# A change to a kernel

A Trainium2 kernel in raw Bass. Each change is traced through the code before it is run; then its result is given, and at the end why.

## The inputs

The reference program's inputs, by name, type and shape:

~~~text
x: float32 [16, 512, 128]
adj: int32 [16, 512, 512]
L0_gnn_W: float32 [128, 128]
L0_gnn_a: float32 [1, 256]
L1_gnn_W: float32 [128, 128]
L1_gnn_a: float32 [256, 1]
L2_gnn_W_w: float32 [128, 128]
L2_gnn_W_b: float32 [128]
L2_gnn_ai_w: float32 [1, 128]
L2_gnn_ai_b: float32 [1]
L2_gnn_aj_w: float32 [1, 128]
L2_gnn_aj_b: float32 [1]
L3_gnn_adj: float32 [1]
L3_gnn_weight: float32 [4, 128, 128]
L3_gnn_bias: float32 [128]
~~~

## The kernel

This version passes the check below. Parts that the changes do not touch are left out, as marked.

~~~python
from contextlib import ExitStack
import concourse.bass as bass
from concourse import mybir
F32 = mybir.dt.float32
BF16 = mybir.dt.bfloat16
I32 = mybir.dt.int32
ALU = mybir.AluOpType
ACT = mybir.ActivationFunctionType
AX = mybir.AxisListType
P = 128
G = 16
N = 512
D = 128
C = N // P
REL = 4
EPS = 1e-5
SLOPE = 0.2
R_MAX = 5.5e34
TINY = 1e-37
LAYERS = 3
S1, S2, DEG = 129, 130, 131
FIRST, ALL_STEPS = -4, 2 + G * (LAYERS + 1)
LAST_ATTENTION, ATTENTION_END = G * LAYERS - 4, G * LAYERS + 2
R_EIGHTY, EXPONENT, BIAS, Z, RZ = range(5)
class Item:
    def __init__(self, l, g, r):
        self.l, self.g, self.r, self.b = l, g, r % 4, r % 2
        self.done = g + (G * l + 1)
        self.of_layer = g + 1
def item(n):
    return Item(n // G, n % G, n % G) if n >= 0 else None
def build(nc, x, adj, adj_rows, w_in, w_out, a_in, b2, ab2, w3, b3, out):
    ctx = ExitStack()
    with ctx:
        def sb(name, shape, dt=F32):
            return ctx.enter_context(nc.sbuf_tensor(name, shape, dt))
        def pb(name, shape, dt=F32):
            return ctx.enter_context(nc.psum_tensor(name, shape, dt))
        sems = {}
        def sem(name):
            if name not in sems:
                sems[name] = ctx.enter_context(nc.semaphore(name))
            return sems[name]
        X = sb("X", [P, G, C, D])
        MT = sb("MT", [P, G, C, N], BF16)
# ... lines 46 to 52 left out
        x_sum = sb("x_sum", [P, 2])
        hx = sb("hx", [P, 4, C, 132])
        h_mean = sb("h_mean", [P, 2, D])
        h_scaled = sb("h_scaled", [P, 2, C, D])
        smax_own = sb("smax_own", [P, 2])
        smax = sb("smax", [P, 2])
        shifts = sb("shifts", [P, 2, 3])
        factors_raw = sb("factors_raw", [P, 2, 3, C])
        factors = sb("factors", [P, 2, 3, C])
        neg_d = sb("neg_d", [P, 2, C])
        q_rows = sb("q_rows", [P, 2, N])
        edge = sb("edge", [P, C, N])
        PT = sb("PT", [P, 2, C, N])
        col_tmp = sb("col_tmp", [P, 2, 5, C])
        col_full = sb("col_full", [P, G, C])
# ... lines 68 to 78 left out
        neg_mean = sb("neg_mean", [P, 2, C])
        offset = sb("offset", [P, 2, C])
        elu_low_arg = sb("elu_low_arg", [P, C, D])
        centered = sb("centered", [P, C, D])
# ... lines 83 to 105 left out
        b2_ab = sb("b2_ab", [P, 2])
        shift_add = sb("shift_add", [P, LAYERS, 3])
# ... lines 108 to 110 left out
        rows_ps = pb("rows_ps", [P, N])
        o_ps = [pb(f"o_ps{b}", [P, C, 256]) for b in range(2)]
# ... lines 113 to 115 left out
        def pipeline(slot, begin, end, items):
            for n in range(begin, end):
                slot(lambda k, n=n: item(n + k) if n + k < items else None, n)
        def last_layers(attention_slot, relation_slot):
            def slot(at, n):
                if n < ATTENTION_END:
                    attention_slot(lambda k: at(k) if at(k) and at(k).l < LAYERS else None, n)
                relation_slot(lambda k: at(k) if at(k) and at(k).l == LAYERS else None, n)
            return slot
        def halves(it):
            return it.of_layer + (G if it.l == 2 else 0)
        def landed(it):
            return 16 * (it.g // 4 + 1)
        def settle(eng):
            eng.wait_ge(sem("ready"), 1)
        def not_binary(eng):
            eng.wait_ge(sem("flag"), 1)
            return eng.value_load(flag_int[0:1, 0:1], min_val=0, max_val=1) > 0
        @block.sync
        def _(sp):
            def load(it):
                if it.g >= 2:
                    sp.wait_ge(sem("mask"), it.of_layer - 2)
                    sp.wait_ge(sem("flag_sum"), it.of_layer - 2)
                sp.dma_start(adj_in[:, it.b, :, :], adj[it.g, :, :, :]).then_inc(sem(f"adj_in{it.r}"), 16)
            def load_x(it):
                sp.dma_start(X[:, it.g, :, :], x[it.g, :, :, :]).then_inc(sem(f"x_in{it.r}"), 16)
# ... lines 143 to 164 left out
        W_IN = 16 * 6
        @block.gpsimd
        def _(pool):
# ... lines 168 to 175 left out
            def mean(it):
# ... lines 177 to 179 left out
                elif it.g >= 2:
                    pool.wait_ge(sem("residual"), it.done - 2)
                pool.wait_ge(sem("h_mean"), halves(it))
                if it.l == 0:
                    pool.wait_ge(sem("empty_row"), it.of_layer)
                pool.tensor_tensor(mean_term[:, it.b, :, :],
                                   h_mean[:, it.b, :].unsqueeze(1).broadcast_to([P, C, D]),
                                   empty_row[:, it.g, :].unsqueeze(2).broadcast_to([P, C, D]),
                                   ALU.mult).then_inc(sem("mean_raw"), 1)
                if it.l == 2:
                    pool.wait_ge(sem("mean_raw"), halves(it))
                    pool.tensor_tensor(mean_term[:, it.b, :, :], mean_term[:, it.b, :, :],
                                       bias2_less_one[:, :].unsqueeze(1).broadcast_to([P, C, D]),
                                       ALU.add).then_inc(sem("mean_term"), 1)
            def add_residual(it):
                if it.g >= 2:
                    pool.wait_ge(sem("y_sum"), it.done - 2)
                pool.wait_ge(sem(f"x_in{it.r}"), landed(it))
                pool.wait_ge(sem("mean_raw"), it.done)
                pool.tensor_tensor(residual[:, it.b, :, :], X[:, it.g, :, :], mean_term[:, it.b, :, :],
                                   ALU.add).then_inc(sem("residual"), 1)
            def scale_h(it):
                pool.wait_ge(sem("rz_col"), it.of_layer)
                pool.wait_ge(sem("att"), it.done - 2)
                pool.tensor_tensor(h_scaled[:, it.b, :, :], hx[:, it.r, :, 1:1 + D],
                                   col_tmp[:, it.b, RZ, :].unsqueeze(2).broadcast_to([P, C, D]),
                                   ALU.mult).then_inc(sem("h_scaled"), 1)
            def find_rstd(it):
                pool.wait_ge(sem("mean_var"), it.done)
                pool.tensor_tensor(var_eps[:, it.b, :], mean_var[:, it.b, :, 1], eps_tile[:], ALU.add)\
                    .then_inc(sem("var_eps"), 1)
                pool.wait_ge(sem("var_eps"), it.done)
                pool.tensor_tensor(rstd[:, it.b, :], var_eps[:, it.b, :], neg_half[:], ALU.pow)\
                    .then_inc(sem("rstd"), 1)
            def find_offset(it):
                pool.tensor_tensor(neg_mean[:, it.b, :], mean_var[:, it.b, :, 0], minus_one[:], ALU.mult)\
                    .then_inc(sem("neg_mean"), 1)
                pool.wait_ge(sem("rstd"), it.done)
                pool.wait_ge(sem("neg_mean"), it.of_layer)
                pool.tensor_tensor(offset[:, it.b, :], neg_mean[:, it.b, :], rstd[:, it.b, :], ALU.mult)\
                    .then_inc(sem("offset"), 1)
            def normalize(it):
                if it.l > 0 or it.g >= 1:
                    pool.wait_ge(sem("x_new"), it.done - 1)
                pool.tensor_tensor(centered[:, :, :], y[:, it.b, :, :],
                                   mean_var[:, it.b, :, 0].unsqueeze(2).broadcast_to([P, C, D]),
                                   ALU.subtract).then_inc(sem("centered"), 1)
                pool.wait_ge(sem("centered"), it.done)
                pool.wait_ge(sem("rstd"), it.done)
                pool.tensor_tensor(X[:, it.g, :, :], centered[:, :, :],
                                   rstd[:, it.b, :].unsqueeze(2).broadcast_to([P, C, D]),
                                   ALU.mult).then_inc(sem("x_new"), 1)
            def elu_low(it):
                pool.wait_ge(sem("elu_exp"), it.done - G)
                pool.tensor_tensor(elu_exp[:, :, :], elu_exp[:, :, :], X[:, it.g, :, :], ALU.add)\
                    .then_inc(sem("elu_low"), 1)
                if it.l == 1:
                    pool.wait_ge(sem("elu_high"), it.of_layer)
                    pool.wait_ge(sem("elu_low"), it.of_layer)
                    pool.tensor_tensor(y[:, it.b, :, :], elu_high[:, :, :], elu_exp[:, :, :], ALU.add)\
                        .then_inc(sem("y_sum"), 1)
            def attention_slot(at, n):
                if at(-1) and at(-1).l == 1:
                    elu_low(at(-1))
                if at(1) and at(1).l != 1:
                    mean(at(1))
                if at(-1) and at(-1).l == 2:
                    elu_low(at(-1))
                if at(-2) and at(-2).l == 2:
                    find_rstd(at(-2))
                if at(-2):
                    normalize(at(-2))
                if at(-1) and at(-1).l != 2:
                    find_rstd(at(-1))
                if at(1) and at(1).l == 0:
                    add_residual(at(1))
                if at(1) and at(1).l == 1:
                    scale_h(at(1))
            def relation_slot(at, n):
                if at(1):
                    it = at(1)
                    pool.wait_ge(sem("y_sum"), it.done - 2)
                    pool.tensor_tensor(residual[:, it.b, :, :], X[:, it.g, :, :],
                                       bias3[:, :].unsqueeze(1).broadcast_to([P, C, D]),
                                       ALU.add).then_inc(sem("residual"), 1)
                if at(-1):
                    find_rstd(at(-1))
                    find_offset(at(-1))
            pipeline(attention_slot, FIRST, LAST_ATTENTION, G * LAYERS)
            pool.wait_ge(sem("w_late"), 32)
            with pool.If(not_binary(pool)):
                pipeline(attention_slot, LAST_ATTENTION, ATTENTION_END, G * LAYERS)
                with pool.Fori(0, G) as g:
                    pool.wait_ge(sem("x_new"), g + (G * 2 + 1))
                    pool.wait_ge(sem("rel_x_new"), g + 1)
                    pool.tensor_copy(x_cur[:, :, :], X[:, g, :, :]).then_inc(sem("rel_x_cur"), 1)
                    pool.tensor_tensor(residual[:, 0, :, :], X[:, g, :, :],
                                       bias3[:, :].unsqueeze(1).broadcast_to([P, C, D]),
                                       ALU.add).then_inc(sem("rel_residual"), 1)
                    pool.wait_ge(sem("rel_mean_var"), g + 1)
                    pool.tensor_tensor(neg_mean[:, 0, :], mean_var[:, 0, :, 0], minus_one[:], ALU.mult)\
# ... lines 281 to 293 left out
        def _(pe):
# ... lines 295 to 302 left out
            def transpose_x(rows):
                for c in range(C):
                    last = pe.transpose(xT_ps[:, c * P:(c + 1) * P], rows[:, c, :], ident[:])
                return last
            def next_transpose(it):
                if it.l > 0 or it.g >= 1:
                    pe.wait_ge(sem("xT"), it.done - 1)
                if it.l == 0:
                    pe.wait_ge(sem(f"x_in{it.r}"), landed(it))
                else:
                    pe.wait_ge(sem("x_new"), it.done - G)
                transpose_x(X[:, it.g, :, :]).then_inc(sem("xT_ps"), 1)
            def project(it):
# ... lines 316 to 318 left out
                        pe.wait_ge(sem("hx"), it.done - 1)
# ... lines 320 to 323 left out
                    pe.wait_ge(sem("hx"), it.done - 1)
# ... lines 325 to 337 left out
                if it.l == 0:
                    for ic in range(C):
                        for jc in range(C):
                            last = pe.matmul(h_ps[:, ic, 130:131], MT[:, it.g, jc, ic * P:(ic + 1) * P],
                                             ones_bf[:, 0:1], start=(jc == 0), stop=(jc == C - 1))
                last.then_inc(sem("h_ps"), 1)
            def spread_max(it):
                pe.wait_ge(sem("smax_own"), it.done)
                pe.transpose(smax_ps, smax_own[:, it.b:it.b + 1].broadcast_to([P, P]), ident[:])\
                    .then_inc(sem("smax_ps"), 1)
            def spread_rows(it):
                if it.l == 1:
                    pe.wait_ge(sem("hx"), it.done)
                else:
                    pe.wait_ge(sem("factors"), halves(it))
                if it.l > 0 or it.g >= 1:
                    pe.wait_ge(sem("edge"), (it.done - 1) * C)
                for c in range(C):
                    col = hx[:, it.r, c, S1:S1 + 1] if it.l == 1 else factors[:, it.b, 0, c:c + 1]
                    last = pe.transpose(rows_ps[:, c * P:(c + 1) * P], col.broadcast_to([P, P]), ident[:])
                last.then_inc(sem("rows_ps"), 1)
            def attend(it):
                pe.wait_ge(sem("PT"), it.done * C)
                if it.l == 1:
                    pe.wait_ge(sem("h_scaled"), it.of_layer)
                for ic in range(C):
                    for jc in range(C):
                        lhsT = PT[:, it.b, jc, ic * P:(ic + 1) * P]
                        if it.l == 1:
                            last = pe.matmul(o_ps[it.b][:, ic, 1:1 + D], lhsT, h_scaled[:, it.b, jc, :],
                                             start=(jc == 0), stop=(jc == C - 1))
                        else:
                            last = pe.matmul(o_ps[it.b][:, ic, 0:1 + D], lhsT, hx[:, it.r, jc, 0:1 + D],
                                             start=(jc == 0), stop=(jc == C - 1))
                last.then_inc(sem("att"), 1)
            def attention_slot(at, n):
                if at(1):
                    spread_rows(at(1))
                if at(2):
                    spread_max(at(2))
                if n == G - 2:
                    pe.wait_ge(sem("flag_own"), 1)
                    pe.wait_ge(sem("xT"), at(3).done)
                    pe.transpose(xT_ps[:, 0:P], flag_own[:, 0:1].broadcast_to([P, P]), ident[:])\
                        .then_inc(sem("flag_ps"), 1)
                    pe.wait_ge(sem("flag_max"), 1)
                if at(4):
                    next_transpose(at(4))
                if at(3):
                    project(at(3))
                if at(0):
                    attend(at(0))
            def relate(o, g, r, first, final):
                for ic in range(C):
                    for jc in range(C):
                        for part in range(3):
                            last = pe.matmul(o[:, ic, 1:1 + D], MT[:, g, jc, ic * P:(ic + 1) * P],
                                             split[:, r, part, jc, :], start=(first and jc == 0 and part == 0),
                                             stop=(final and jc == C - 1 and part == 2),
                                             skip_group_check=not (first and final))
                return last
            def relation_slot(at, n):
                if at(4):
                    next_transpose(at(4))
                if at(3):
                    project(at(3))
                if at(0):
                    it = at(0)
                    pe.wait_ge(sem("split"), it.of_layer)
                    if it.g < 2:
                        pe.wait_ge(sem("y_lin"), G - 1 + it.g)
                    else:
                        pe.wait_ge(sem("y_sum"), it.done - 2)
                    relate(o_ps[it.b], it.g, it.r, True, True).then_inc(sem("att"), 1)
# ... lines 412 to 432 left out
        def _(act):
# ... lines 434 to 444 left out
            def take_xT(it):
                act.wait_ge(sem("xT_ps"), it.done)
                if it.l > 0 or it.g >= 2:
                    act.wait_ge(sem("h_ps"), it.done - 2)
                extra = dict(accum_out=x_sum[:, it.b:it.b + 1]) if it.l in (0, 2) else {}
                act.activation(xT[:, it.b, :], xT_ps[:], ACT.Copy, **extra).then_inc(sem("xT"), 1)
            def take_h(it):
                act.wait_ge(sem("h_ps"), it.done)
                if it.l == LAYERS:
                    act.copy(split[:, it.r, 0, :, :], h_ps[:, :, 0:D]).then_inc(sem("split_hi"), 1)
                    return
                if it.l in (0, 2):
                    if it.l > 0 or it.g >= 2:
                        act.wait_ge(sem("mean_raw"), halves(it) - 2)
                    act.activation(h_mean[:, it.b, :].rearrange("p (e d) -> p e d", e=2), h_mean_ps, ACT.Copy,
                                   scale=1.0 / N).then_inc(sem("h_mean"), 1)
                width = 131 if it.l == 0 else 130
                act.copy(hx[:, it.r, :, 1:1 + width], h_ps[:, :, 0:width]).then_inc(sem("hx"), 1)
            def node_factors(it):
                act.wait_ge(sem("shifts"), halves(it))
                for f, (s, scale) in enumerate(((S1, 1 - SLOPE), (S2, 1.0), (S2, SLOPE))):
                    last = act.activation(factors_raw[:, it.b, f, :], hx[:, it.r, :, s], ACT.Exp,
                                          scale=scale, bias=shifts[:, it.b, f:f + 1])
                last.then_inc(sem("factors_raw"), 1)
            def take_rows(it):
                act.wait_ge(sem("rows_ps"), it.done)
                if it.g >= 1:
                    act.wait_ge(sem("edge_lin"), (it.of_layer - 1) * C)
                act.copy(q_rows[:, 0, :], rows_ps[:])
                act.activation(q_rows[:, 1, :], rows_ps[:], ACT.Copy, scale=SLOPE).then_inc(sem("rows_taken"), 1)
            def edges(it, cs):
                if cs[0] == 0:
                    if it.l == 1:
                        act.wait_ge(sem("col_bias"), it.of_layer)
                    else:
                        act.wait_ge(sem("rows_ps"), it.done)
                        act.wait_ge(sem("neg_d"), halves(it))
                for c in cs:
                    if it.l == 1:
                        act.wait_ge(sem("edge_lin"), (it.of_layer - 1) * C + (c + 1))
                        act.activation(edge[:, c, :], edge[:, c, :], ACT.Exp, bias=col_tmp[:, it.b, BIAS, c:c + 1],
                                       scale=col_full[:, it.g, c:c + 1]).then_inc(sem("edge"), 1)
                    else:
                        if it.l > 0 or it.g >= 1:
                            act.wait_ge(sem("PT"), (it.done - 2) * C + (c + 1))
                        act.activation(edge[:, c, :], rows_ps[:], ACT.Relu, bias=neg_d[:, it.b, c:c + 1],
                                       scale=factors[:, it.b, 1, c:c + 1]).then_inc(sem("edge"), 1)
            def elu(it):
                if it.l > 1 or it.g >= 1:
                    act.wait_ge(sem("elu_exp"), it.done - (G + 1))
                if it.l == 1:
                    act.wait_ge(sem("att"), it.done)
                    lin_ps = o_ps[it.b][:, :, 1:1 + D]
                    act.activation(elu_low_arg[:, :, :], lin_ps, ACT.Relu, scale=-1.0)\
                        .then_inc(sem("elu_low_arg"), 1)
                    act.wait_ge(sem("y_sum"), it.done - 1)
                    act.activation(elu_high[:, :, :], lin_ps, ACT.Relu).then_inc(sem("elu_high_raw"), 1)
                else:
                    act.wait_ge(sem("y_lin"), it.of_layer)
                    act.activation(elu_low_arg[:, :, :], lin[:, it.b, :, :], ACT.Relu, scale=-1.0,
                                   bias=minus_one[:, 0:1]).then_inc(sem("elu_low_arg"), 1)
                    act.wait_ge(sem("y_sum"), it.done - 1)
                act.wait_ge(sem("elu_low_arg"), it.done - G)
                act.activation(elu_exp[:, :, :], elu_low_arg[:, :, :], ACT.Exp, scale=-1.0)\
                    .then_inc(sem("elu_exp"), 1)
                if it.l == 1:
                    act.wait_ge(sem("elu_high_raw"), it.of_layer)
                    act.activation(elu_high[:, :, :], elu_high[:, :, :], ACT.Identity, bias=minus_one[:, 0:1])\
                        .then_inc(sem("elu_high"), 1)
            def normalize(b, g, offset_sem, done, name):
                act.wait_ge(offset_sem, done)
                for c in range(C):
                    last = act.activation(X[:, g, c, :], y[:, b, c, :], ACT.Identity, bias=offset[:, b, c:c + 1],
                                          scale=rstd[:, b, c:c + 1])
                last.then_inc(sem(name), 1)
            def flag(it):
                act.wait_ge(sem(f"adj_in{it.r}"), landed(it))
                if it.g >= 1:
                    act.wait_ge(sem("flag_sum"), it.of_layer - 1)
                act.activation(square_out[:, :], adj_in[:, it.b, :, :].rearrange("p c i -> p (c i)"), ACT.Square,
                               bias=minus_half[:, 0:1], accum_out=flag_sum[:, it.g, :])\
                    .then_inc(sem("flag_sum"), 1)
            def attention_slot(at, n):
                if at(1) and at(1).l == 1:
                    take_rows(at(1))
                if at(-1) and at(-1).l == 1:
                    elu(at(-1))
                if at(1):
                    edges(at(1), (0, 1))
                if at(2) and at(2).l in (0, 2):
                    node_factors(at(2))
                if at(-1) and at(-1).l == 2:
                    elu(at(-1))
                if at(1):
                    edges(at(1), (2, 3))
                if at(3):
                    take_h(at(3))
                if at(4):
                    take_xT(at(4))
                if at(4) and at(4).l == 0:
                    flag(at(4))
            def relation_slot(at, n):
                if at(4):
                    take_xT(at(4))
                if at(3):
                    take_h(at(3))
                if at(-2):
                    it = at(-2)
                    if n == G * LAYERS + 2:
                        act.wait_ge(sem("x_new"), G * LAYERS)
                    normalize(it.b, it.g, sem("offset"), it.of_layer, "x_new")
                    act.wait_ge(sem("x_new"), it.done)
                    act.dma_start(out[it.g, :, :, :], X[:, it.g, :, :]).then_inc(sem("out"), 16)
                if at(3):
                    it = at(3)
                    act.wait_ge(sem("split_rest"), it.of_layer)
                    act.copy(split[:, it.r, 1, :, :], rest[:, :, :]).then_inc(sem("split_mid"), 1)
# ... lines 562 to 577 left out
        def _(dve):
            dve.memset(minus_half[:], -0.5)
            dve.memset(ones_bf[:], 1.0).then_inc(sem("ready"), 1)
            dve.memset(shift_add[:], 0.0)
            for f, value in enumerate((1 - SLOPE, -1.0, -SLOPE, -SLOPE, -1.0)):
                dve.memset(shift_k[:, f:f + 1], value)
            dve.memset(hx[:, :, :, 0:1], 1.0).then_inc(sem("ones"), 1)
            dve.wait_ge(sem("wa"), 1)
            dve.tensor_scalar(bias2_less_one[:, :], bias2[:, :], -1.0, None, ALU.add)
            dve.tensor_tensor(b2_ab[:, :], b2_a[:, :], ab2_sb[:, :], ALU.add).then_inc(sem("b2_ab"), 1)
            dve.wait_ge(sem("b2_ab"), 1)
            dve.wait_ge(sem("ones"), 1)
            dve.tensor_scalar(shift_add[:, 2, 0:1], b2_ab[:, 0:1], b2_ab[:, 1:2], 1 - SLOPE, ALU.add,
                              ALU.mult).then_inc(sem("shift_add"), 1)
            dve.wait_ge(sem("shift_add"), 1)
            def mask(it):
                dve.wait_ge(sem(f"adj_in{it.r}"), landed(it))
                dve.tensor_scalar(MT[:, it.g, :, :], adj_in[:, it.b, :, :], 0, None, ALU.not_equal)\
                    .then_inc(sem("mask"), 1)
            def own_max(it):
                dve.wait_ge(sem("hx"), it.done)
                if it.l == 0:
                    dve.tensor_scalar(empty_row[:, it.g, :], hx[:, it.r, :, DEG], 0.0, None, ALU.is_equal)\
                        .then_inc(sem("empty_row"), 1)
                if it.l == 1:
                    dve.tensor_scalar(col_tmp[:, it.b, R_EIGHTY, :], hx[:, it.r, :, S2], 1 - SLOPE, None,
                                      ALU.mult).then_inc(sem("r_eighty"), 1)
                s = S1 if it.l == 1 else S2
                dve.tensor_reduce(smax_own[:, it.b:it.b + 1], hx[:, it.r, :, s], AX.X, ALU.max)\
                    .then_inc(sem("smax_own"), 1)
            def take_max(it):
                dve.wait_ge(sem("smax_ps"), it.done)
                dve.tensor_reduce(smax[:, it.b:it.b + 1], smax_ps, AX.XY, ALU.max).then_inc(sem("smax"), 1)
            def node_shifts(it):
                dve.wait_ge(sem("smax"), it.done)
                if it.l in (0, 2):
                    dve.scalar_tensor_tensor(out=shifts[:, it.b, :], in0=shift_k[:, 0:3],
                                             scalar=smax[:, it.b:it.b + 1], in1=shift_add[:, it.l, :],
                                             op0=ALU.mult, op1=ALU.add).then_inc(sem("shifts"), 1)
                else:
                    dve.scalar_tensor_tensor(out=shifts[:, it.b, 0:2], in0=shift_k[:, 3:5],
                                             scalar=smax[:, it.b:it.b + 1], in1=shift_add[:, 1, 0:2],
                                             op0=ALU.mult, op1=ALU.add).then_inc(sem("col_shifts"), 1)
            def exponents(it):
                t = col_tmp[:, it.b, :, :]
                dve.wait_ge(sem("col_shifts"), it.of_layer)
                dve.wait_ge(sem("r_eighty"), it.of_layer)
                dve.scalar_tensor_tensor(out=t[:, EXPONENT, :], in0=t[:, R_EIGHTY, :],
                                         scalar=shifts[:, it.b, 0:1],
                                         in1=shifts[:, it.b, 1:2].broadcast_to([P, C]),
                                         op0=ALU.add, op1=ALU.min).then_inc(sem("exponent"), 1)
            def node_factors(it):
                dve.wait_ge(sem("factors_raw"), halves(it))
                dve.tensor_scalar(factors[:, it.b, :, :], factors_raw[:, it.b, :, :], R_MAX, TINY, ALU.min,
                                  ALU.max).then_inc(sem("factors"), 1)
                dve.tensor_scalar(neg_d[:, it.b, :], factors_raw[:, it.b, 2, :], -1.0, -TINY, ALU.mult, ALU.min)\
                    .then_inc(sem("neg_d"), 1)
            def column_terms(it):
                t = col_tmp[:, it.b, :, :]
                dve.wait_ge(sem("exponent"), it.of_layer)
                dve.tensor_tensor(t[:, BIAS, :], t[:, EXPONENT, :], col_full[:, it.g, :], ALU.mult)\
                    .then_inc(sem("col_bias"), 1)
                dve.wait_ge(sem("rows_taken"), it.of_layer)
                for c in range(C):
                    dve.scalar_tensor_tensor(out=edge[:, c, :], in0=q_rows[:, 1, :], scalar=t[:, R_EIGHTY, c:c + 1],
                                             in1=q_rows[:, 0, :], op0=ALU.subtract, op1=ALU.max)\
                        .then_inc(sem("edge_lin"), 1)
            def weights(it, cs):
                if cs[0] == 0 and (it.l > 0 or it.g >= 2):
                    dve.wait_ge(sem("att"), it.done - 2)
                for c in cs:
                    dve.wait_ge(sem("edge"), (it.done - 1) * C + (c + 1))
                    m = MT[:, it.g, c, :]
                    if it.l == 1:
                        dve.scalar_tensor_tensor(out=PT[:, it.b, c, :], in0=m, scalar=empty_col[:, it.g, c:c + 1],
                                                 in1=edge[:, c, :], op0=ALU.max, op1=ALU.mult,
                                                 accum_out=col_tmp[:, it.b, Z, c:c + 1]).then_inc(sem("PT"), 1)
                    else:
                        extra = dict(accum_out=col_sum[:, it.b, c:c + 1]) if it.l == 0 else {}
                        dve.scalar_tensor_tensor(out=PT[:, it.b, c, :], in0=edge[:, c, :],
                                                 scalar=factors[:, it.b, 2, c:c + 1], in1=m, op0=ALU.add,
                                                 op1=ALU.mult, **extra).then_inc(sem("PT"), 1)
            def find_empty_columns(it):
                dve.wait_ge(sem("PT"), it.done * C)
                dve.tensor_scalar(empty_col[:, it.g, :], col_sum[:, it.b, :], 0.0, None, ALU.is_equal)\
                    .then_inc(sem("empty_col"), 1)
            def column_sums(it):
                dve.wait_ge(sem("PT"), it.done * C)
                z = col_tmp[:, it.b, Z, :]
                dve.tensor_scalar(z, z, TINY, None, ALU.max).then_inc(sem("z_col"), 1)
            def column_factors(it):
                dve.wait_ge(sem("z_col"), it.of_layer)
                dve.reciprocal(col_tmp[:, it.b, RZ, :], col_tmp[:, it.b, Z, :]).then_inc(sem("rz_col"), 1)
            def row_sums(it):
                dve.wait_ge(sem("att"), it.done)
                dve.tensor_scalar(z_row[:, it.b, :], o_ps[it.b][:, :, 0], TINY, None, ALU.max)\
                    .then_inc(sem("z_row"), 1)
            def row_factors(it):
                dve.wait_ge(sem("z_row"), halves(it))
                dve.reciprocal(rz_row[:, it.b, :], z_row[:, it.b, :]).then_inc(sem("rz_row"), 1)
            def take_out(it):
                o = o_ps[it.b]
                if it.l not in (0, 2):
                    dve.wait_ge(sem("att"), it.done)
                if it.l == 2:
                    dve.wait_ge(sem("y_sum"), it.done - 2)
                elif it.l > 0 or it.g >= 2:
                    dve.wait_ge(sem("x_new"), it.done - 2)
# ... lines 686 to 701 left out
            def add_elu(it):
                dve.wait_ge(sem("elu_low"), it.done - G)
                dve.wait_ge(sem("x_new"), it.done - 2)
                dve.scalar_tensor_tensor(out=y[:, it.b, :, :], in0=lin[:, it.b, :, :], scalar=-1.0,
                                         in1=elu_exp[:, :, :], op0=ALU.max, op1=ALU.add).then_inc(sem("y_sum"), 1)
            def moments(b, y_sem, stats_sem, done):
                dve.wait_ge(y_sem, done)
                for c in range(C):
                    last = dve.bn_stats(stats[:, c, :], y[:, b, c, :])
                last.then_inc(stats_sem, 1)
            def mean_and_variance(b, stats_sem, done, name):
                settle(dve)
                dve.wait_ge(stats_sem, done)
                for c in range(C):
                    last = dve.bn_aggr(mean_var[:, b, c, :], stats[:, c, :])
                last.then_inc(sem(name), 1)
            def finish(it):
                if it.l > 0 or it.g >= 1:
                    dve.wait_ge(sem("mean_var"), it.done - 1)
                moments(it.b, sem("y_sum"), sem("stats"), it.done)
            def aggregate(it):
                mean_and_variance(it.b, sem("stats"), it.done, "mean_var")
# ... lines 724 to 746 left out
            def attention_slot(at, n):
                if n == G - 1:
                    with dve.If(not_binary(dve)):
                        rebuild_masks()
                    dve.wait_ge(sem("empty_col"), G)
                    dve.tensor_scalar(col_full[:, :, :], empty_col[:, :, :], -1.0, 1.0, ALU.mult, ALU.add)\
                        .then_inc(sem("col_full"), 1)
                    dve.wait_ge(sem("col_full"), 1)
                if at(-1) and at(-1).l in (0, 2):
                    row_sums(at(-1))
                if at(2):
                    take_max(at(2))
                if at(-1) and at(-1).l in (0, 2):
                    row_factors(at(-1))
                if at(2):
                    node_shifts(at(2))
                if at(1) and at(1).l == 1:
                    column_terms(at(1))
                if at(2) and at(2).l == 1:
                    exponents(at(2))
                if at(-1) and at(-1).l != 1:
                    take_out(at(-1))
                if at(-2) and at(-2).l == 2:
                    add_elu(at(-2))
                    finish(at(-2))
                if at(1):
                    weights(at(1), (0, 1))
                if at(4) and at(4).l == 0:
                    mask(at(4))
                if at(2) and at(2).l in (0, 2):
                    node_factors(at(2))
                if at(-2) and at(-2).l == 2:
                    aggregate(at(-2))
                if at(-1) and at(-1).l != 2:
                    finish(at(-1))
                if at(1):
                    weights(at(1), (2, 3))
                if at(3):
                    own_max(at(3))
                if at(1) and at(1).l == 1:
                    column_sums(at(1))
                if at(-1) and at(-1).l != 2:
                    aggregate(at(-1))
                if at(1) and at(1).l == 0:
                    find_empty_columns(at(1))
                if at(1) and at(1).l == 1:
                    column_factors(at(1))
                if n == G - 3:
                    dve.wait_ge(sem("flag_sum"), G)
                    dve.tensor_reduce(flag_own[:, 0:1], flag_sum[:, :, 0], AX.X, ALU.max).then_inc(sem("flag_own"), 1)
                    dve.wait_ge(sem("flag_ps"), 1)
                    dve.tensor_reduce(flag_own[:, 1:2], xT_ps[:, 0:P], AX.X, ALU.max).then_inc(sem("flag_max"), 1)
                    dve.wait_ge(sem("flag_max"), 1)
                    dve.tensor_scalar(flag_int[:, :], flag_own[:, 1:2], 0.25 * C * N, None, ALU.is_gt)\
                        .then_inc(sem("flag"), 1)
            def relation_slot(at, n):
                if at(3):
                    it = at(3)
                    dve.wait_ge(sem("split_hi"), it.of_layer)
                    if it.g >= 1:
                        dve.wait_ge(sem("split"), it.of_layer - 1)
                    dve.tensor_tensor(rest[:, :, :], h_ps[:, :, 0:D], split[:, it.r, 0, :, :], ALU.subtract)\
                        .then_inc(sem("split_rest"), 1)
                if at(-1):
                    take_out(at(-1))
                    finish(at(-1))
                    aggregate(at(-1))
                if at(3):
                    dve.wait_ge(sem("split_mid"), it.of_layer)
                    dve.tensor_tensor(split[:, it.r, 2, :, :], rest[:, :, :], split[:, it.r, 1, :, :], ALU.subtract)\
                        .then_inc(sem("split"), 1)
# ... lines 818 to 849 left out
def kernel(x, adj, L0_gnn_W, L0_gnn_a, L1_gnn_W, L1_gnn_a, L2_gnn_W_w, L2_gnn_W_b, L2_gnn_ai_w, L2_gnn_ai_b,
# ... lines 851 to 870 left out
    args = [nc.dram_tensor(name, a.shape, mybir.dt.from_np(a.dtype), kind="ExternalInput").ap()
            for name, a in arrays.items()]
    out = nc.dram_tensor("out", (G, P, C, D), F32, kind="ExternalOutput").ap()
# ... lines 874 to 877 left out
~~~

## The check

Each version is built for the chip and then run in the instruction-level simulator with its race detector on. The run must end, and the outputs must be finite and agree with the reference within bounds. A version can fail by a data race, a semaphore race, a deadlock, NaN or inf, wrong values, a read of memory that it has not written, or a refusal by the build. The simulator fills memory that was never written with NaN and refuses most reads of bytes that still belong to an earlier tile.

## Change 1, to the kernel above

~~~diff
--- before.py
+++ after.py
@@ -15,12 +15,12 @@
 REL = 4
 EPS = 1e-5
 SLOPE = 0.2
-R_MAX = 5.5e34
+FLOOR = 1e-30
 TINY = 1e-37
 LAYERS = 3
 S1, S2, DEG = 129, 130, 131
 FIRST, ALL_STEPS = -4, 2 + G * (LAYERS + 1)
-LAST_ATTENTION, ATTENTION_END = G * LAYERS - 4, G * LAYERS + 2
+LAST_ATTENTION, ATTENTION_END = G * LAYERS - 4, G * LAYERS + 3
 R_EIGHTY, EXPONENT, BIAS, Z, RZ = range(5)
 class Item:
     def __init__(self, l, g, r):
@@ -53,13 +53,12 @@
         x_sum = sb("x_sum", [P, 2])
         hx = sb("hx", [P, 4, C, 132])
         h_mean = sb("h_mean", [P, 2, D])
-        h_scaled = sb("h_scaled", [P, 2, C, D])
+        h_scaled = sb("h_scaled", [P, 2, C, 132])
         smax_own = sb("smax_own", [P, 2])
         smax = sb("smax", [P, 2])
         shifts = sb("shifts", [P, 2, 3])
         factors_raw = sb("factors_raw", [P, 2, 3, C])
         factors = sb("factors", [P, 2, 3, C])
-        neg_d = sb("neg_d", [P, 2, C])
         q_rows = sb("q_rows", [P, 2, N])
         edge = sb("edge", [P, C, N])
         PT = sb("PT", [P, 2, C, N])
@@ -199,10 +198,16 @@
                 pool.tensor_tensor(residual[:, it.b, :, :], X[:, it.g, :, :], mean_term[:, it.b, :, :],
                                    ALU.add).then_inc(sem("residual"), 1)
             def scale_h(it):
-                pool.wait_ge(sem("rz_col"), it.of_layer)
-                pool.wait_ge(sem("att"), it.done - 2)
-                pool.tensor_tensor(h_scaled[:, it.b, :, :], hx[:, it.r, :, 1:1 + D],
-                                   col_tmp[:, it.b, RZ, :].unsqueeze(2).broadcast_to([P, C, D]),
+                if it.l == 1:
+                    pool.wait_ge(sem("rz_col"), it.of_layer)
+                    by, first = col_tmp[:, it.b, RZ, :], 1
+                else:
+                    pool.wait_ge(sem("factors"), halves(it))
+                    by, first = factors[:, it.b, 2, :], 0
+                if it.l > 0 or it.g >= 2:
+                    pool.wait_ge(sem("att"), it.done - 2)
+                pool.tensor_tensor(h_scaled[:, it.b, :, first:1 + D], hx[:, it.r, :, first:1 + D],
+                                   by.unsqueeze(2).broadcast_to([P, C, 1 + D - first]),
                                    ALU.mult).then_inc(sem("h_scaled"), 1)
             def find_rstd(it):
                 pool.wait_ge(sem("mean_var"), it.done)
@@ -212,19 +217,19 @@
                 pool.tensor_tensor(rstd[:, it.b, :], var_eps[:, it.b, :], neg_half[:], ALU.pow)\
                     .then_inc(sem("rstd"), 1)
             def find_offset(it):
+                done = it.g + 1 + G * ((it.l > 0) + (it.l > 2))
                 pool.tensor_tensor(neg_mean[:, it.b, :], mean_var[:, it.b, :, 0], minus_one[:], ALU.mult)\
                     .then_inc(sem("neg_mean"), 1)
                 pool.wait_ge(sem("rstd"), it.done)
-                pool.wait_ge(sem("neg_mean"), it.of_layer)
+                pool.wait_ge(sem("neg_mean"), done)
                 pool.tensor_tensor(offset[:, it.b, :], neg_mean[:, it.b, :], rstd[:, it.b, :], ALU.mult)\
                     .then_inc(sem("offset"), 1)
             def normalize(it):
-                if it.l > 0 or it.g >= 1:
-                    pool.wait_ge(sem("x_new"), it.done - 1)
+                pool.wait_ge(sem("x_new"), it.done - 1)
                 pool.tensor_tensor(centered[:, :, :], y[:, it.b, :, :],
                                    mean_var[:, it.b, :, 0].unsqueeze(2).broadcast_to([P, C, D]),
                                    ALU.subtract).then_inc(sem("centered"), 1)
-                pool.wait_ge(sem("centered"), it.done)
+                pool.wait_ge(sem("centered"), it.of_layer)
                 pool.wait_ge(sem("rstd"), it.done)
                 pool.tensor_tensor(X[:, it.g, :, :], centered[:, :, :],
                                    rstd[:, it.b, :].unsqueeze(2).broadcast_to([P, C, D]),
@@ -247,18 +252,22 @@
                     elu_low(at(-1))
                 if at(-2) and at(-2).l == 2:
                     find_rstd(at(-2))
-                if at(-2):
+                    find_offset(at(-2))
+                if at(-2) and at(-2).l == 1:
                     normalize(at(-2))
                 if at(-1) and at(-1).l != 2:
                     find_rstd(at(-1))
+                if at(-1) and at(-1).l == 0:
+                    find_offset(at(-1))
                 if at(1) and at(1).l == 0:
                     add_residual(at(1))
-                if at(1) and at(1).l == 1:
+                if at(1):
                     scale_h(at(1))
             def relation_slot(at, n):
                 if at(1):
                     it = at(1)
                     pool.wait_ge(sem("y_sum"), it.done - 2)
+                    pool.wait_ge(sem("x_new"), it.done - G)
                     pool.tensor_tensor(residual[:, it.b, :, :], X[:, it.g, :, :],
                                        bias3[:, :].unsqueeze(1).broadcast_to([P, C, D]),
                                        ALU.add).then_inc(sem("residual"), 1)
@@ -350,25 +359,23 @@
                     pe.wait_ge(sem("hx"), it.done)
                 else:
                     pe.wait_ge(sem("factors"), halves(it))
-                if it.l > 0 or it.g >= 1:
-                    pe.wait_ge(sem("edge"), (it.done - 1) * C)
+                last = item(it.done - 2)
+                if last and last.l == 1:
+                    pe.wait_ge(sem("rows_taken"), last.of_layer)
+                elif last:
+                    pe.wait_ge(sem("PT"), last.done * C)
                 for c in range(C):
                     col = hx[:, it.r, c, S1:S1 + 1] if it.l == 1 else factors[:, it.b, 0, c:c + 1]
                     last = pe.transpose(rows_ps[:, c * P:(c + 1) * P], col.broadcast_to([P, P]), ident[:])
                 last.then_inc(sem("rows_ps"), 1)
             def attend(it):
                 pe.wait_ge(sem("PT"), it.done * C)
-                if it.l == 1:
-                    pe.wait_ge(sem("h_scaled"), it.of_layer)
+                pe.wait_ge(sem("h_scaled"), it.done)
+                first = 1 if it.l == 1 else 0
                 for ic in range(C):
                     for jc in range(C):
-                        lhsT = PT[:, it.b, jc, ic * P:(ic + 1) * P]
-                        if it.l == 1:
-                            last = pe.matmul(o_ps[it.b][:, ic, 1:1 + D], lhsT, h_scaled[:, it.b, jc, :],
-                                             start=(jc == 0), stop=(jc == C - 1))
-                        else:
-                            last = pe.matmul(o_ps[it.b][:, ic, 0:1 + D], lhsT, hx[:, it.r, jc, 0:1 + D],
-                                             start=(jc == 0), stop=(jc == C - 1))
+                        last = pe.matmul(o_ps[it.b][:, ic, first:1 + D], PT[:, it.b, jc, ic * P:(ic + 1) * P],
+                                         h_scaled[:, it.b, jc, first:1 + D], start=(jc == 0), stop=(jc == C - 1))
                 last.then_inc(sem("att"), 1)
             def attention_slot(at, n):
                 if at(1):
@@ -462,7 +469,7 @@
                 act.copy(hx[:, it.r, :, 1:1 + width], h_ps[:, :, 0:width]).then_inc(sem("hx"), 1)
             def node_factors(it):
                 act.wait_ge(sem("shifts"), halves(it))
-                for f, (s, scale) in enumerate(((S1, 1 - SLOPE), (S2, 1.0), (S2, SLOPE))):
+                for f, (s, scale) in enumerate(((S1, SLOPE - 1), (S2, 1 - SLOPE), (S2, SLOPE))):
                     last = act.activation(factors_raw[:, it.b, f, :], hx[:, it.r, :, s], ACT.Exp,
                                           scale=scale, bias=shifts[:, it.b, f:f + 1])
                 last.then_inc(sem("factors_raw"), 1)
@@ -474,21 +481,11 @@
                 act.activation(q_rows[:, 1, :], rows_ps[:], ACT.Copy, scale=SLOPE).then_inc(sem("rows_taken"), 1)
             def edges(it, cs):
                 if cs[0] == 0:
-                    if it.l == 1:
-                        act.wait_ge(sem("col_bias"), it.of_layer)
-                    else:
-                        act.wait_ge(sem("rows_ps"), it.done)
-                        act.wait_ge(sem("neg_d"), halves(it))
+                    act.wait_ge(sem("col_bias"), it.of_layer)
                 for c in cs:
-                    if it.l == 1:
-                        act.wait_ge(sem("edge_lin"), (it.of_layer - 1) * C + (c + 1))
-                        act.activation(edge[:, c, :], edge[:, c, :], ACT.Exp, bias=col_tmp[:, it.b, BIAS, c:c + 1],
-                                       scale=col_full[:, it.g, c:c + 1]).then_inc(sem("edge"), 1)
-                    else:
-                        if it.l > 0 or it.g >= 1:
-                            act.wait_ge(sem("PT"), (it.done - 2) * C + (c + 1))
-                        act.activation(edge[:, c, :], rows_ps[:], ACT.Relu, bias=neg_d[:, it.b, c:c + 1],
-                                       scale=factors[:, it.b, 1, c:c + 1]).then_inc(sem("edge"), 1)
+                    act.wait_ge(sem("edge_lin"), it.g * C + (c + 1))
+                    act.activation(edge[:, c, :], edge[:, c, :], ACT.Exp, bias=col_tmp[:, it.b, BIAS, c:c + 1],
+                                   scale=col_full[:, it.g, c:c + 1]).then_inc(sem("edge"), 1)
             def elu(it):
                 if it.l > 1 or it.g >= 1:
                     act.wait_ge(sem("elu_exp"), it.done - (G + 1))
@@ -517,6 +514,11 @@
                     last = act.activation(X[:, g, c, :], y[:, b, c, :], ACT.Identity, bias=offset[:, b, c:c + 1],
                                           scale=rstd[:, b, c:c + 1])
                 last.then_inc(sem(name), 1)
+            def take_norm(it):
+                if it.l > 0 and it.g == 0:
+                    act.wait_ge(sem("x_new"), it.done - 1)
+                done = it.g + 1 + G * ((it.l > 0) + (it.l > 2))
+                normalize(it.b, it.g, sem("offset"), done, "x_new")
             def flag(it):
                 act.wait_ge(sem(f"adj_in{it.r}"), landed(it))
                 if it.g >= 1:
@@ -529,14 +531,18 @@
                     take_rows(at(1))
                 if at(-1) and at(-1).l == 1:
                     elu(at(-1))
-                if at(1):
+                if at(1) and at(1).l == 1:
                     edges(at(1), (0, 1))
                 if at(2) and at(2).l in (0, 2):
                     node_factors(at(2))
                 if at(-1) and at(-1).l == 2:
                     elu(at(-1))
-                if at(1):
+                if at(1) and at(1).l == 1:
                     edges(at(1), (2, 3))
+                if at(-2) and at(-2).l == 0:
+                    take_norm(at(-2))
+                if at(-3) and at(-3).l == 2:
+                    take_norm(at(-3))
                 if at(3):
                     take_h(at(3))
                 if at(4):
@@ -550,9 +556,7 @@
                     take_h(at(3))
                 if at(-2):
                     it = at(-2)
-                    if n == G * LAYERS + 2:
-                        act.wait_ge(sem("x_new"), G * LAYERS)
-                    normalize(it.b, it.g, sem("offset"), it.of_layer, "x_new")
+                    take_norm(it)
                     act.wait_ge(sem("x_new"), it.done)
                     act.dma_start(out[it.g, :, :, :], X[:, it.g, :, :]).then_inc(sem("out"), 16)
                 if at(3):
@@ -579,7 +583,7 @@
             dve.memset(minus_half[:], -0.5)
             dve.memset(ones_bf[:], 1.0).then_inc(sem("ready"), 1)
             dve.memset(shift_add[:], 0.0)
-            for f, value in enumerate((1 - SLOPE, -1.0, -SLOPE, -SLOPE, -1.0)):
+            for f, value in enumerate((SLOPE - 1, SLOPE - 1, -SLOPE, -SLOPE, -1.0)):
                 dve.memset(shift_k[:, f:f + 1], value)
             dve.memset(hx[:, :, :, 0:1], 1.0).then_inc(sem("ones"), 1)
             dve.wait_ge(sem("wa"), 1)
@@ -587,7 +591,7 @@
             dve.tensor_tensor(b2_ab[:, :], b2_a[:, :], ab2_sb[:, :], ALU.add).then_inc(sem("b2_ab"), 1)
             dve.wait_ge(sem("b2_ab"), 1)
             dve.wait_ge(sem("ones"), 1)
-            dve.tensor_scalar(shift_add[:, 2, 0:1], b2_ab[:, 0:1], b2_ab[:, 1:2], 1 - SLOPE, ALU.add,
+            dve.tensor_scalar(shift_add[:, 2, 0:1], b2_ab[:, 0:1], b2_ab[:, 1:2], SLOPE - 1, ALU.add,
                               ALU.mult).then_inc(sem("shift_add"), 1)
             dve.wait_ge(sem("shift_add"), 1)
             def mask(it):
@@ -628,10 +632,10 @@
                                          op0=ALU.add, op1=ALU.min).then_inc(sem("exponent"), 1)
             def node_factors(it):
                 dve.wait_ge(sem("factors_raw"), halves(it))
-                dve.tensor_scalar(factors[:, it.b, :, :], factors_raw[:, it.b, :, :], R_MAX, TINY, ALU.min,
+                if it.l > 0 or it.g >= 2:
+                    dve.wait_ge(sem("h_scaled"), it.done - 2)
+                dve.tensor_scalar(factors[:, it.b, :, :], factors_raw[:, it.b, :, :], 1.0, FLOOR, ALU.min,
                                   ALU.max).then_inc(sem("factors"), 1)
-                dve.tensor_scalar(neg_d[:, it.b, :], factors_raw[:, it.b, 2, :], -1.0, -TINY, ALU.mult, ALU.min)\
-                    .then_inc(sem("neg_d"), 1)
             def column_terms(it):
                 t = col_tmp[:, it.b, :, :]
                 dve.wait_ge(sem("exponent"), it.of_layer)
@@ -643,19 +647,22 @@
                                              in1=q_rows[:, 0, :], op0=ALU.subtract, op1=ALU.max)\
                         .then_inc(sem("edge_lin"), 1)
             def weights(it, cs):
-                if cs[0] == 0 and (it.l > 0 or it.g >= 2):
-                    dve.wait_ge(sem("att"), it.done - 2)
+                if cs[0] == 0:
+                    if it.l > 0 or it.g >= 2:
+                        dve.wait_ge(sem("att"), it.done - 2)
+                    if it.l != 1:
+                        dve.wait_ge(sem("rows_ps"), it.done)
                 for c in cs:
-                    dve.wait_ge(sem("edge"), (it.done - 1) * C + (c + 1))
                     m = MT[:, it.g, c, :]
                     if it.l == 1:
+                        dve.wait_ge(sem("edge"), it.g * C + (c + 1))
                         dve.scalar_tensor_tensor(out=PT[:, it.b, c, :], in0=m, scalar=empty_col[:, it.g, c:c + 1],
                                                  in1=edge[:, c, :], op0=ALU.max, op1=ALU.mult,
                                                  accum_out=col_tmp[:, it.b, Z, c:c + 1]).then_inc(sem("PT"), 1)
                     else:
                         extra = dict(accum_out=col_sum[:, it.b, c:c + 1]) if it.l == 0 else {}
-                        dve.scalar_tensor_tensor(out=PT[:, it.b, c, :], in0=edge[:, c, :],
-                                                 scalar=factors[:, it.b, 2, c:c + 1], in1=m, op0=ALU.add,
+                        dve.scalar_tensor_tensor(out=PT[:, it.b, c, :], in0=rows_ps[:],
+                                                 scalar=factors[:, it.b, 1, c:c + 1], in1=m, op0=ALU.max,
                                                  op1=ALU.mult, **extra).then_inc(sem("PT"), 1)
             def find_empty_columns(it):
                 dve.wait_ge(sem("PT"), it.done * C)
~~~

### Trace

1. The diff, in order:
 - `FLOOR` replaces `R_MAX`; `ATTENTION_END` goes from 50 to 51.
 - `h_scaled` rows widen from 128 to 132 (+128 bytes); `neg_d` goes (-32 bytes).
 - Pool: `scale_h` serves all layers; `find_offset` counts per layer; `normalize` is for l=1 only, with `centered` counted by `of_layer`; the relation residual waits on `x_new`.
 - PE: `spread_rows` waits on `rows_taken` or `PT`; `attend` always reads `h_scaled`.
 - ACT: new exponent scales; `edges` only for l=1; `take_norm` writes X for l=0, 2, 3.
 - DVE: new `shift_k` signs, clamp to [1e-30, 1], `h_scaled` wait, `rows_ps` read in `weights`.

2. Algebra. Old weight: max(exp(.8(s1+M))·exp(s2-M), exp(.2(s2-M))). New: max(exp(-.8(s1+M)), exp(.8(s2-M)))·exp(.2(s2-M)). The ratio is exp(-.8(s1+M)), constant per row, which the row sum in `o_ps[..,0]` cancels. Clamping the row term at 1 is harmless, as the column term never exceeds 1. The layer-2 bias term has the matching sign through `SLOPE - 1`. Column 0 of `h_scaled` is factor 2 times the ones of `hx`, so the denominator carries the same factor. `col_sum` now sums max(..)·m with each term at least 1e-30, so `is_equal 0.0` still finds empty columns. Both floors together could underflow, but only with a logit spread of hundreds.

3. Legality. `in0=rows_ps[:]` is one PSUM input with `m` and the scalar in SBUF; the Trainium skill's PSUM page allows one PSUM tensor input to VectorE. GpSimd's new operands are all SBUF. The matmul is 129 columns wide, inside one bank.

4. `rows_ps` reuse. Item 0: `item(-1)` is None, so no wait. Item 1: `last` is item 0, PT >= 4. Item 16: PT >= 64. Item 17: `rows_taken` >= 1. Item 32: `rows_taken` >= 16. Each covers the only reader of the previous rows (DVE in l=0/2, ACT in l=1). DVE waits `rows_ps >= it.done`. No bank conflict follows.

5. `edge` is now counted only in l=1: items 16 and 31 wait 1..4 and 61..64, and `edge_lin` has the same numbers. `column_terms` overwrites `edge` after `column_sums` of the previous item waited PT. Closed.

6. Does losing l=2's `edge` chain expose `o_ps`? ACT `elu(30)` reads `o_ps[0]` in slot 31; `attend(32)` overwrites it. `attend` needs PT >= 132. DVE slot 31 issues `weights(32,(2,3))` after `node_factors(33)`, which waits for `factors_raw`, issued by ACT after `elu(30)`; ACT is strict FIFO on the Trainium skill's TensorE page. `finish(30)` also waits `y_sum` 31, which follows that elu. Item 33 is covered by `finish(31)`.

7. `h_scaled` and `hx`. `scale_h(it)` waits `att >= it.done - 2`, covering the matmul two items back in the same slot; items 0 and 1 need none. `take_h` of item n+3 overwrites the `hx` slot of item n-1; its `h_ps` comes from PE after `attend(n-1)`, which waited `h_scaled`. Column 0: DVE waits `ones` before any `factors` increment, which Pool waits on.

8. `factors`: `node_factors(n+2)` waits `h_scaled >= n+1`, so Pool has read item n's third factor. PE's read of the first is covered by DVE's earlier `rows_ps` waits; DVE's own read of the second is covered by its `factors_raw` wait, since ACT's `node_factors` first waits `shifts`, which DVE raises after that read.

9. Counts in `find_offset`: l=0 gives 1..16, l=2 17..32, l=3 33..48, one increment each of `neg_mean` and `offset`. `take_norm` uses the same formula. `x_new`: ACT 1..16; Pool's first l=1 `normalize` waits 16; ACT at item 32 waits 32; at item 48 waits 48. Mixed increments are ordered.

10. Could Pool overwrite `y` while ACT reads it? `elu_low(16)` writes `y[0]` last read by `take_norm(14)`, ACT slot 16. It waits `elu_exp` 1 from ACT slot 17, after that read. `elu_low(17)` likewise follows `take_norm(15)`, since `elu(17)` is in slot 18. In l=0 `take_out` waits `x_new >= it.done - 2`, in l=2 `add_elu` does. `rstd`, `offset` and `mean_var` follow through `y_sum` and `mean_var`. X reads by `add_residual` precede `y_sum`, hence `offset`.

11. Deadlock in a middle slot of l=0. Pool `scale_h(n+1)` needs `factors` from DVE slot n-1 and `att` from PE slot n-1. `attend(n)` needs Pool slot n-1. DVE `node_factors(n+2)` needs `h_scaled(n)` from Pool slot n-1. ACT `take_norm(n-2)` needs Pool slot n-1. All point backwards. In l=2, ACT slot n needs `offset` for n-3 from Pool slot n-1; `add_elu(n-2)` needs `x_new` of n-4 from ACT slot n-1; again backwards. Flag at slot 13: PE slot 14 first needs PT 60 and factors 15, both issued by DVE earlier in slot 13.

12. The end. `take_norm(47)` runs at slot 50, inside `ATTENTION_END` = 51, before relation `take_norm(48)` on ACT. DVE `take_out(49)` in slot 50 waits `x_new` 48; its offset comes from Pool slot 49. Residual for item 63 waits `x_new` 48. In the extra slot 50 the other attention slots see only None. The non-binary loops, `take_out`, `mean` and `project` are partly left out, so their inner waits cannot be checked.

13. Precision: ACT's y·rstd + offset replaces subtract-then-multiply; fp32 cancellation is small for ordinary rows, and the relation layer already uses this form.

14. No fault was found. The riskiest new access is `attend(32)` on `o_ps[0]` without the old edge chain, closed by `dve.wait_ge(sem("factors_raw"), halves(it))` ahead of the last PT increments. A pass is forecast, with residual risk in the left-out branches and numerical bounds.

Verdict before the run: it passes the check (chance of passing: 83 in 100).

### Result

The version passed the check. It also gave the right result on a Trainium2 chip.

## Why change 1 passed

A near version failed with a data race:

~~~text
RaceCondition: Single-core race (core 0)
WRITE(factors) without proper synchronization with prior op READ(factors) which is Pool instruction #13, but this WRITE is only synchronized with Pool instructions through #11.
Prior Instruction I-215 :  PL TensorTensor wait:S[factors]>=1 out=[dt.float32@h_scaled_set:[[1056, 128], [132, 4], [1, 129]]] in=[dt.float32@hx_set:[[2112, 128], [132, 4], [1, 129]], dt.float32@factors_set+8:[[24, 128], [1, 4], [0, 129]]] op=AluOpType.mult  update:S[h_scaled]++1
[cut]
~~~

From that version to this one:

~~~diff
--- before.py
+++ after.py
@@ -633,4 +633,6 @@
             def node_factors(it):
                 dve.wait_ge(sem("factors_raw"), halves(it))
+                if it.l > 0 or it.g >= 2:
+                    dve.wait_ge(sem("h_scaled"), it.done - 2)
                 dve.tensor_scalar(factors[:, it.b, :, :], factors_raw[:, it.b, :, :], 1.0, FLOOR, ALU.min,
                                   ALU.max).then_inc(sem("factors"), 1)
~~~

The easiest place to break was reuse of the two-slot `factors`. Formerly DVE itself read factor 2 in `weights`. Now Pool reads it in `scale_h` (`factors[:, it.b, 2, :]`), so DVE's rewrite must be ordered after Pool's read.

Item 2 uses slot 0 again. Its `node_factors` runs in DVE slot 0, while the first DVE wait on `att` that would cover item 0's scaling comes later. The line that holds is `dve.wait_ge(sem("h_scaled"), it.done - 2)`: for item 2, `done` is 3 and the wait is for 1, the increment made by Pool's item 0 multiply. Items 0 and 1 write fresh slots and skip it.

The near version lacks only those two lines. Its message names the prior read, I-215: `wait:S[factors]>=1`, `factors_set+8`, `update:S[h_scaled]++1`. Offset 8 is slot 0, factor 2 (2 × C), so this is `scale_h` of item 0. The write's instruction is cut; it is likely `node_factors` of item 2. DVE was ordered with Pool only through #11, and the read is #13.

The deciding rule comes from the message: a write needs an order after another engine's earlier read. The Trainium skill likewise says that engines synchronize only through semaphores.

The trace in hindsight. The forecast was right. Step 8 closed the near version's fault: `node_factors(n+2)` waits for `h_scaled` n+1, which recounts correctly.

Step 11 is false in one number: "PE slot 14 first needs PT 60 and factors 15". `spread_rows(15)` waits `halves(it)`, which is 16; PT 60 is right. Item 15's `node_factors` still runs in DVE slot 13 before the flag block, so the conclusion stands.

Step 14 ranks `attend(32)` as riskiest; the near run shows `factors` reuse as a real hazard.

Steps 7 and 10 lean on partly left-out `project` and `take_out`; step 12 admits this. The pass settles the numerical doubts of steps 2 and 13 for the inputs run. Whether the left-out non-binary branch ran is not shown.

To carry over. When a change moves the read of a double-buffered operand from the engine that rewrites it to another engine, check that the rewrite waits, directly or through a chain of other engines' waits, on a semaphore incremented by that new reader for the item two back.
